# A change to a kernel

A Trainium2 kernel in raw Bass. Each change is traced through the code before it is run; then its result is given, and at the end why.

## The inputs

From the reference program:

~~~python
kernel_name = 'mk_xattn_ffn_d1_seqx_r4_3314e6'
~~~

The reference program's inputs, by name, type and shape:

~~~text
x: float32 [4, 512, 256]
ctx_1024: float32 [4, 1024, 256]
L0_xattn_cos: float32 [1024, 32]
L0_xattn_sin: float32 [1024, 32]
L0_xattn_ln_lat_g: float32 [256]
L0_xattn_ln_lat_b: float32 [256]
L0_xattn_ln_ctx_g: float32 [256]
L0_xattn_ln_ctx_b: float32 [256]
L0_xattn_Wq: float32 [256, 1024]
L0_xattn_Wkv: float32 [256, 2048]
L0_xattn_Wo: float32 [1024, 256]
L0_xattn_bo: float32 [256]
L0_ffn_expert_sel: float32 [16, 256]
L0_ffn_keys: float32 [16, 256, 128]
L0_ffn_values: float32 [16, 128, 256]
~~~

## The kernel

This version passes the check below. Parts that the changes do not touch are left out, as marked.

~~~python
from contextlib import ExitStack
import concourse.bass as bass
from concourse import mybir
F32 = mybir.dt.float32
F32R = mybir.dt.float32r
ALU = mybir.AluOpType
ACT = mybir.ActivationFunctionType
P = 128
DMA = 16
B, NQ, D = 4, 512, 256
S = 1024
HEADS, DH = 16, 64
INNER = HEADS * DH
KT = D // P
PAIRS = HEADS // 2
NPAIR = B * PAIRS
STEPS = 8
ALL = B * NQ
EXPERTS, HID = 16, 128
CHUNKS = ALL // 512
PER = 512 // P
# ... lines 22 to 26 left out
LAG = 2
POOL_STEPS = (2, 4, 6)
DVE_STEPS = (0, 1, 3, 5, 7)
def wait(eng, sem, value):
    if isinstance(value, int) and value <= 0:
        return
    eng.wait_ge(sem, value)
def raw(t):
    return t[:].bitcast(F32)
class Shared:
    pass
def shared_state(nc, st):
    def sb(name, shape, dt=F32):
        return st.enter_context(nc.sbuf_tensor(name, shape, dt))
    def sem(name):
        return st.enter_context(nc.semaphore(name))
    sh = Shared()
    sh.yT = sb("yT", [P, 2, ALL])
    sh.ident = sb("ident", [P, P])
    sh.x2_head = sb("x2_head", [P, PER, D])
    sh.xT_hi = sb("xT_hi", [P, 2, KT, NQ], F32R)
    sh.xT_lo = sb("xT_lo", [P, 2, KT, NQ], F32R)
    sh.wide_hi = sb("wide_hi", [P, 2, KT, S], F32R)
    sh.wide_lo = sb("wide_lo", [P, 2, KT, S], F32R)
    sh.sel_w = sb("sel_w", [P, KT, EXPERTS])
    sh.sel_hi = sb("sel_hi", [P, KT, P], F32R)
    sh.sel_lo = sb("sel_lo", [P, KT, P], F32R)
    sh.gate = sb("gate", [EXPERTS, 512])
    sh.o_raw = sb("o_raw", [P, NQ])
    sh.den = sb("den", [P, NQ])
    sh.o_hi = sb("o_hi", [P, NQ], F32R)
    sh.o_lo = sb("o_lo", [P, NQ], F32R)
    sh.w_hi1 = sb("w_hi1", [P, WC], F32R)
    sh.w_lo1 = sb("w_lo1", [P, WC], F32R)
    sh.k32 = sb("k32", [P, S])
    sh.w_raw = sb("w_raw", [P, WC])
# ... lines 63 to 69 stand in the diff
    sh.w_split = sem("w_split")
    sh.y_projected = sem("y_projected")
    sh.y_added = sem("y_added")
    sh.logits_ready = sem("logits_ready")
    sh.gate_exp = sem("gate_exp")
    sh.gate_plus = sem("gate_plus")
    sh.gate_ready = sem("gate_ready")
    sh.gate_stored = sem("gate_stored")
    sh.key_split = sem("key_split")
    sh.first_gates = sem("first_gates")
    sh.first_values = sem("first_values")
    return sh
def product(pe, out, terms, start=True, stop=True):
    for i, (lhsT, rhs) in enumerate(terms):
        mm = pe.matmul(out, lhsT, rhs, start=start and i == 0, stop=stop and i == len(terms) - 1)
    return mm
def project_y(pe, sh, n, mt, w_hi, w_lo):
    if mt == 0:
        wait(pe, sh.o_split, n + 1)
        if isinstance(n, int) and n >= NPAIR - 3:
            wait(pe, sh.w_split, n + 3)
# ... lines 91 to 103 stand in the diff
    dve.tensor_copy(sh.o_hi[:], sh.o_raw[:]).then_inc(sh.o_hi_done, 1)
    wait(dve, sh.o_hi_done, n + 1)
    dve.tensor_tensor(sh.o_lo[:], sh.o_raw[:], sh.o_hi[:], ALU.subtract).then_inc(sh.o_split, 1)
def add_y(dve, sh, n, mt):
    wait(dve, sh.y_projected, 2 * n + 1 + mt)
    wait(dve, sh.y_added, 2 * n - 1 + mt)
    acc = sh.yT[:, mt, bass.ds((n // PAIRS) * NQ, NQ)]
    dve.tensor_tensor(acc, sh.job_ps[mt][:], acc, ALU.add).then_inc(sh.y_added, 1)
def logits(pe, sh, rhs_hi, rhs_lo):
    terms = []
    for k in range(KT):
        terms += [(sh.sel_hi[:, k, :], rhs_hi(k)), (sh.sel_hi[:, k, :], rhs_lo(k)), (sh.sel_lo[:, k, :], rhs_hi(k))]
    product(pe, sh.job_ps[0][:], terms).then_inc(sh.logits_ready, 1)
def exp_gate(act, sh, c):
    wait(act, sh.logits_ready, c + 1)
    wait(act, sh.gate_stored, DMA * c)
    act.activation(sh.gate[:], sh.job_ps[0][0:EXPERTS, :], ACT.Exp, scale=-1.0).then_inc(sh.gate_exp, 1)
def invert_gate(dve, sh, c, half):
    if half == 0:
        wait(dve, sh.gate_exp, c + 1)
        dve.tensor_scalar(sh.gate[:], sh.gate[:], 1.0, None, ALU.add).then_inc(sh.gate_plus, 1)
        wait(dve, sh.gate_plus, c + 1)
    part = sh.gate[:, 256 * half:256 * half + 256]
    dve.reciprocal(part, part).then_inc(sh.gate_ready, 1)
def store_gates(sp, sh, sel_dram, c):
# ... lines 129 to 135 stand in the diff
        def psum(name, shape):
            return st.enter_context(nc.psum_tensor(name, shape, F32))
        def sem(name):
            return st.enter_context(nc.semaphore(name))
        yT, ident, job_ps, x2_head = sh.yT, sh.ident, sh.job_ps, sh.x2_head
        xT_hi, xT_lo, ctxT_hi, ctxT_lo = sh.xT_hi, sh.xT_lo, sh.wide_hi, sh.wide_lo
        o_raw, den, k32, w_raw = sh.o_raw, sh.den, sh.k32, sh.w_raw
        ident_ready, o_evac, o_split, w_split = sh.ident_ready, sh.o_evac, sh.o_split, sh.w_split
        y_projected, y_added = sh.y_projected, sh.y_added
        cos_sb = sb("cos_sb", [P, S])
        sin_sb = sb("sin_sb", [P, S])
        col_sb = sb("col_sb", [P, 10])
        ctx_raw = [sb(f"ctx_raw{i}", [P, D]) for i in range(2)]
        x_raw = [sb(f"x_raw{i}", [64, D]) for i in range(2)]
        bn_c = sb("bn_c", [P, 6])
        bn_x = sb("bn_x", [64, 6])
        mv_c = [sb(f"mv_c{i}", [P, 2]) for i in range(2)]
        mv_x = [sb(f"mv_x{i}", [64, 2]) for i in range(2)]
        var_sb = [sb(f"var_sb{i}", [P, 2]) for i in range(2)]
        rstd_sb = [sb(f"rstd_sb{i}", [P, 2]) for i in range(2)]
        power = sb("power", [P, 2])
        carry_pool = sb("carry_pool", [P, 2])
        carry_dve = sb("carry_dve", [P, 1])
        carry_act = sb("carry_act", [P, 1])
        ctx_n = sb("ctx_n", [P, D])
        x_n = sb("x_n", [64, D])
        ctx_t32 = sb("ctx_t32", [P, KT, P])
        x_t32 = sb("x_t32", [P, KT, 64])
        bn_h = sb("bn_h", [P, PER, 6])
        mv_h = sb("mv_h", [P, PER, 2])
        var_h = sb("var_h", [P, PER])
        rstd_h = sb("rstd_h", [P, PER])
        w_hi = [sb("w_hi0", [P, WC], F32R), sh.w_hi1]
        w_lo = [sb("w_lo0", [P, WC], F32R), sh.w_lo1]
        k_swap = sb("k_swap", [P, S])
        k_stack = [[sb(f"k_stack{i}{h}", [P, S], F32R) for h in range(2)] for i in range(2)]
        q_hi = sb("q_hi", [P, NQ], F32R)
        q_lo = sb("q_lo", [P, NQ], F32R)
        q_hh = [sb(f"q_hh{h}", [P, NQ], F32R) for h in range(2)]
        q_ll = [sb(f"q_ll{h}", [P, NQ], F32R) for h in range(2)]
        vT32 = sb("vT32", [P, S])
        v_hi = [sb(f"v_hi{i}", [P, S // P * 3 * DH], F32R) for i in range(2)]
        v_lo = [sb(f"v_lo{i}", [P, S // P * 3 * DH], F32R) for i in range(2)]
        probs = [sb(f"probs{i}", [P, 2, NQ]) for i in range(2)]
        p_hi = [sb(f"p_hi{i}", [P, 2, NQ], F32R) for i in range(2)]
        p_lo = [sb(f"p_lo{i}", [P, 2, NQ], F32R) for i in range(2)]
        score_ps = [psum(f"score_ps{i}", [P, 2, NQ]) for i in range(2)]
        o_ps = [psum(f"o_ps{h}", [P, NQ]) for h in range(2)]
# ... lines 184 to 244 left out
        def v_part(v, tiles):
            return v[:, tiles.start * 3 * DH:tiles.stop * 3 * DH].rearrange("p (t a d) -> p t a d", a=3, d=DH)[:, :, 0:3:2, :]
# ... lines 247 to 261 left out
        first_xn = [den[0:64, i * D:(i + 1) * D] for i in range(2)]
# ... lines 263 to 269 left out
        def _(sp):
            def load_tile(t):
                slot = t % 2 if isinstance(t, int) else t_slot[0]
                tt = t % (B * STEPS)
                sp.dma_start(ctx_raw[slot][:], ctx_in[bass.ds(tt * P, P), :]).then_inc(tile_loaded[slot], DMA)
                sp.dma_start(x_raw[slot][:], x[bass.ds(tt * 64, 64), :]).then_inc(tile_loaded[slot], DMA)
            t_slot = [0]
            def load_weights(w, has_wo=True):
                wait(sp, w_split, w)
                p = w % PAIRS
                for which, src, off in ((0, Wq, 0), (1, Wkv, 0), (2, Wkv, INNER)):
# ... lines 281 to 284 left out
                    ).then_inc(w_loaded, DMA)
                pw = (w + PAIRS - 2) % PAIRS
                sp.dma_start(w_raw[:, 3 * KT * P:], Wo[bass.ds(pw * P, P), :]).then_inc(w_loaded, DMA)
            def swap_k(p):
                wait(sp, k_evac, 2 * p + 2)
                wait(sp, k_roped, p)
                for q in range(4):
                    a, b = 32 * q, 32 * (q ^ 1)
                    sp.dma_start(k_swap[a:a + 32, :], k32[b:b + 32, :]).then_inc(k_swapped, DMA)
            def stack_q(p, h):
                wait(sp, scores_ready, STEPS * (p - 1) + 4 * (h + 1))
                src = slice(DH * h, DH * h + DH)
                for half in range(2):
                    dst = slice(DH * half, DH * half + DH)
                    sp.dma_start(raw(q_hh[h])[dst, :], raw(q_hi)[src, :]).then_inc(q_stacked[h], DMA)
                    sp.dma_start(raw(q_ll[h])[dst, :], raw(q_lo)[src, :]).then_inc(q_stacked[h], DMA)
            def load_rows(i):
                sp.dma_start(rows_c[i], ctx_in[512 * i:512 * (i + 1), :].rearrange("(t p) d -> p t d", p=P)
                             ).then_inc(rows_loaded[i], DMA)
                sp.dma_start(rows_x[i], x[256 * i:256 * (i + 1), :].rearrange("(t p) d -> p t d", p=64)
                             ).then_inc(rows_loaded[i], DMA)
            load_rows(0)
            sp.dma_start(col_sb[:], cols).then_inc(cols_loaded, DMA)
            load_weights(0)
            load_rows(1)
            for q in range(4):
                rows = slice(32 * q, 32 * q + 32)
                sp.dma_start(cos_sb[rows, :], cosT).then_inc(consts_loaded, DMA)
                sp.dma_start(sin_sb[rows, :], sinT).then_inc(consts_loaded, DMA)
            load_tile(8)
            load_tile(9)
            load_weights(1)
            swap_k(0)
            sp.wait_ge(q_split, 1)
            stack_q(0, 0)
            stack_q(0, 1)
# ... lines 321 to 338 stand in the diff
            for k in range(KT):
                sp.dma_start(sh.sel_w[:, k, :], selT[k * P:(k + 1) * P, :]).then_inc(head_loaded, DMA)
            with sp.Fori(1, NPAIR // 2 - 1) as m:
# ... lines 342 to 347 stand in the diff
                k, e = lot // 2, 8 * (lot % 2)
                sp.dma_start(key_raw[lot][:].rearrange("p (e h) -> p e h", h=HID),
                             keys[e:e + 8, k * P:(k + 1) * P, :].rearrange("e d h -> d e h")).then_inc(keys_loaded, DMA)
            sp.wait_ge(w_split, NPAIR + 2)
            sp.dma_start(w_raw[:].rearrange("p (e d) -> p e d", d=D),
                         values[0:4, :, :].rearrange("e h d -> h e d")).then_inc(sh.first_values, DMA)
            store_gates(sp, sh, sel_dram, 0)
            sp.wait_ge(sh.gate_stored, DMA)
            sp.wait_ge(k_split, 2 * NPAIR)
            sp.dma_start(k32[:], sel_dram[0, 0:2, :].rearrange("e n -> (e n)").partition_broadcast(P)
                         ).then_inc(sh.first_gates, DMA)
        @block.gpsimd
        def _(pool):
            pool.memset(ident[:], 0.0).then_inc(ident_zero, 1)
            pool.wait_ge(ident_zero, 1)
            pool.affine_select(out=ident[:], in_=ident[:], compare_op=ALU.not_equal, fill=1.0, base=0,
                               pattern=[[-1, P]], channel_multiplier=1).then_inc(ident_ready, 1)
            def rstd(t, slot):
                wait(pool, stats_ready, 2 * t + 2)
                wait(pool, normed, 2 * (t - 1))
                pool.tensor_tensor(rstd_sb[slot][:], var_sb[slot][:], power[:], ALU.pow).then_inc(rstd_ready, 1)
            def split_first(t):
                pool.wait_ge(tile_hi, 2 * t + 2)
                bp, cs = t // STEPS, t % STEPS
                c_at, x_at = slice(cs * P, cs * P + P), slice(cs * 64, cs * 64 + 64)
                pool.tensor_tensor(ctxT_lo[:, bp, :, c_at], first_ct[t % 2], ctxT_hi[:, bp, :, c_at],
                                   ALU.subtract).then_inc(tile_split, 1)
                pool.tensor_tensor(xT_lo[:, bp, :, x_at], first_xt[t % 2], xT_hi[:, bp, :, x_at],
                                   ALU.subtract).then_inc(tile_split, 1)
            def split_tile(t):
                wait(pool, affine_done, 4 * t + 4)
                wait(pool, v_projected, 2 * (t - STEPS))
                bp = (t // STEPS) % 2
                cs = t % STEPS
                c_hi = ctxT_hi[:, bass.ds(bp, 1), :, bass.ds(cs * P, P)]
                c_lo = ctxT_lo[:, bass.ds(bp, 1), :, bass.ds(cs * P, P)]
# ... lines 384 to 418 left out
            for v, fill in ((v_hi, 1.0), (v_lo, 0.0)):
                for i in range(2):
                    middle = raw(v[i]).rearrange("p (t a d) -> p t a d", a=3, d=DH)[:, :, 1, :]
# ... lines 422 to 438 left out
            def iteration(n, par, project, prep):
                if prep:
                    rstd(n + FIRST_TILES, par)
                split_probs(n, 2)
                if project:
                    rope_times(n + 1)
                round_weights(n + 2, par)
                split_probs(n, 4)
                round_rest(n + 2, par)
                split_weights(n + 2, par)
                split_probs(n, 6)
                if prep:
                    split_tile(n + FIRST_TILES)
            iteration(0, 0, True, True)
            iteration(1, 1, True, True)
            with pool.Fori(1, NPAIR // 2 - 1) as m:
                iteration(2 * m, 0, True, True)
                iteration(2 * m + 1, 1, True, True)
            n = NPAIR - 2
# ... lines 458 to 461 left out
            def head_norm(t):
# ... lines 463 to 465 left out
                pool.wait_ge(tile_loaded[0], 2 * DMA * ((NPAIR - 2 + FIRST_TILES) // 2 - 3))
# ... lines 467 to 475 left out
            n = NPAIR - 1
# ... lines 477 to 484 left out
        def _(pe):
# ... lines 486 to 491 left out
            def ctx_cols(t, p, half):
                return lambda k: t[:, bass.ds((p // PAIRS) % 2, 1), k, bass.ds(half * 512, 512)]
# ... lines 494 to 503 left out
            def project_k(p, par, half):
                if half == 0:
                    wait(pe, tile_split, 2 * (p + STEPS))
                    wait(pe, w_split, p + 1)
                wait(pe, y_added, 2 * (p - 2) - 1 + half)
                if isinstance(p, int) and p <= 2:
                    wait(pe, v_split, 2 * p - 1 + half)
                product(pe, job_ps[half][:], split_terms(par, 1, ctx_cols(ctxT_hi, p, half), ctx_cols(ctxT_lo, p, half))
# ... lines 512 to 516 left out
            def project_v(p, par, half):
                if half == 0:
                    wait(pe, q_split, p + 1)
                product(pe, job_ps[half][:], split_terms(par, 2, ctx_cols(ctxT_hi, p, half), ctx_cols(ctxT_lo, p, half))
                        ).then_inc(v_projected, 1)
            def turn_v(p, half):
                if half == 0:
                    wait(pe, v_evac, 2 * p + 2)
                for j in range(4):
                    tr = pe.transpose(job_ps[half][:, j * P:(j + 1) * P],
                                      vT32[:, (4 * half + j) * P:(4 * half + j + 1) * P], ident[:])
                tr.then_inc(v_turned, 1)
            def scores(n, s, par):
# ... lines 530 to 535 left out
                for j in range(2):
                    tile = 2 * (s % 4) + j
                    keys = k_stack[par][h][:, tile * P:(tile + 1) * P]
                    mm = product(pe, score_ps[s % 2][:, j, :], [(keys, q_hh[h][:]), (keys, q_ll[h][:])])
                mm.then_inc(scores_ready, 1)
            def attend(n, s, par):
# ... lines 542 to 546 left out
                if s % 4 == 0:
                    wait(pe, o_evac[h], 2 * n)
                wait_split(pe, n, s)
                for j in range(2):
                    tile = 2 * (s % 4) + j
                    at = tile * 3 * DH + DH * h
# ... lines 553 to 567 left out
            def first_product(which, half, done):
# ... lines 569 to 571 left out
                else:
                    cols_ = lambda t: lambda k: t[:, 0, k, half * 512:(half + 1) * 512]
                    terms = split_terms(0, which, cols_(ctxT_hi), cols_(ctxT_lo))
                product(pe, job_ps[half][:], terms).then_inc(done, 1)
# ... lines 576 to 608 left out
            def iteration(n, par, project, prep, first=False, head=False):
                nxt = 1 - par
                for s in range(STEPS):
                    scores(n, s, par)
                    if project:
# ... lines 614 to 617 left out
                        if s == 3:
                            if prep:
# ... lines 620 to 622 left out
                        if s == 4:
                            if head:
                                pe.wait_ge(head_added, 1)
                            if prep:
# ... lines 627 to 630 left out
                    if head:
                        if project and s == 3:
                            pe.wait_ge(k_evac, 2 * n + 4)
                            head_turn_y(0)
                        if not project and s == 0:
                            pe.wait_ge(y_added, 2 * (n - 1))
                            head_turn_y(2)
                        if not project and s == 1:
                            head_turn_x(0)
                        if not project and s == 3:
                            pe.wait_ge(head_added, 2)
                            head_turn_x(2)
                        if not project and s == 5:
# ... lines 644 to 646 left out
                    if s == 7 and not first:
                        if not project:
                            pe.wait_ge(sh.gate_exp, 1)
                        if project:
# ... lines 651 to 654 left out
                    elif not first:
                        attend(n - 1, s - LAG + STEPS, nxt)
                    if s == 7 and not first:
                        if project:
                            wait(pe, v_split, 2 * n + 4)
                        project_y(pe, sh, n - 1, 1, w_hi[nxt], w_lo[nxt])
            iteration(0, 0, True, True, first=True)
            iteration(1, 1, True, True)
            with pe.Fori(1, NPAIR // 2 - 1) as m:
                iteration(2 * m, 0, True, True)
                iteration(2 * m + 1, 1, True, True)
            iteration(NPAIR - 2, 0, True, False, head=True)
            iteration(NPAIR - 1, 1, False, False, head=True)
            for s in range(STEPS - LAG, STEPS):
                attend(NPAIR - 1, s, 1)
        @block.scalar
        def _(act):
# ... lines 672 to 680 left out
            def evac_k(p, half):
                wait(act, k_projected, 2 * p + 1 + half)
                wait(act, k_split, 2 * p)
                act.copy(k32[:, half * 512:(half + 1) * 512], job_ps[half][:]).then_inc(k_evac, 1)
# ... lines 685 to 689 left out
            def evac_v(p, half):
                wait(act, v_projected, 2 * p + 1 + half)
                wait(act, v_turned, 2 * p)
                act.copy(vT32[:, half * 512:(half + 1) * 512], job_ps[half][:]).then_inc(v_evac, 1)
            def round_v(p, par, half):
                wait(act, v_turned, 2 * p + 1 + half)
                wait(act, pv_done, STEPS * (p - 1))
                act.copy(v_part(v_hi[par], slice(4 * half, 4 * half + 4)),
                         job_ps[half][:].rearrange("p (t a d) -> p t a d", t=4, a=2)).then_inc(v_hi_done, 1)
            def round_k(p, par, h):
                wait(act, k_roped, p + 1)
                wait(act, scores_ready, STEPS * (p - 1))
                rows = slice(DH * h, DH * h + DH)
                act.copy(k_stack[par][h][rows, :], k32[rows, :]).then_inc(k_hi_done, 1)
            def exp(n, s):
# ... lines 705 to 707 left out
                act.activation(probs[s % 2][:], score_ps[s % 2][:], ACT.Exp, scale=DH ** -0.5).then_inc(exp_done, 1)
# ... lines 709 to 713 left out
            def evac_o(n, h):
                wait(act, pv_done, STEPS * n + 4 * h + 4)
                wait(act, o_split, n)
                dst = slice(DH * h, DH * h + DH)
                other = slice(DH * (1 - h), DH * (1 - h) + DH)
                act.copy(o_raw[dst, :], o_ps[h][dst, :]).then_inc(o_evac[h], 1)
                act.copy(den[dst, :], o_ps[h][other, :]).then_inc(o_evac[h], 1)
# ... lines 721 to 759 left out
            def head_round(t):
                act.wait_ge(tile_split, 2 * (NPAIR - 2 + FIRST_TILES))
# ... lines 762 to 764 left out
            def round_keys(lot):
                act.wait_ge(tile_split, 2 * (NPAIR - 2 + FIRST_TILES))
                act.wait_ge(keys_loaded, 4 * DMA)
                act.copy(lot_part(ctxT_hi, lot), key_raw[lot][:]).then_inc(key_hi_done, 1)
            def iteration(n, par, project, prep, first=False, head=False):
                for s in range(STEPS):
                    exp(n, s)
                    if project:
                        if s < 2:
                            evac_k(n + 1, s)
                        if s == 2:
                            round_q(n + 1)
                        if s == 3:
                            if prep:
                                affine(n + FIRST_TILES)
                            evac_v(n + 1, 0)
                        if s == 4:
                            evac_v(n + 1, 1)
                        if s in (5, 6):
                            round_v(n + 1, 1 - par, s - 5)
                            round_k(n + 1, 1 - par, s - 5)
                    if s == 2 and not first:
                        evac_o(n - 1, 1)
                    if head:
                        if s in (1, 3):
                            head_round(s - 1)
                        if s == 5:
                            exp_gate(act, sh, 0)
                        if s >= 4:
                            round_keys(s - 4)
                    if s == 7:
                        evac_o(n, 0)
                    round_probs(n, s)
            iteration(0, 0, True, True, first=True)
            iteration(1, 1, True, True)
            with act.Fori(1, NPAIR // 2 - 1) as m:
                iteration(2 * m, 0, True, True)
                iteration(2 * m + 1, 1, True, True)
            iteration(NPAIR - 2, 0, True, False)
            iteration(NPAIR - 1, 1, False, False, head=True)
            evac_o(NPAIR - 1, 1)
        @block.vector
        def _(dve):
# ... lines 808 to 859 left out
            def split_k(p, par, h):
                wait(dve, k_hi_done, 2 * p + 1 + h)
                rows = slice(DH * h, DH * h + DH)
                other = slice(DH * (1 - h), DH * (1 - h) + DH)
                dve.tensor_tensor(k_stack[par][h][other, :], k32[rows, :], k_stack[par][h][rows, :],
                                  ALU.subtract).then_inc(k_split, 1)
            def split_v(p, par, half):
                wait(dve, v_hi_done, 2 * p + 1 + half)
                tiles = slice(4 * half, 4 * half + 4)
                dve.tensor_tensor(v_part(v_lo[par], tiles), job_ps[half][:].rearrange("p (t a d) -> p t a d", t=4, a=2),
# ... lines 870 to 919 left out
                dve.tensor_tensor(rows, job_ps[1][:].rearrange("p (i d) -> p i d", i=2), rows,
                                  ALU.add).then_inc(head_added, 1)
                dve.wait_ge(head_added, t // 2 + 1)
                for i in (t, t + 1):
                    dve.bn_stats(bn_h[:, i, :], x2_head[:, i, :]).then_inc(head_bn, 1)
                for i in (t, t + 1):
                    dve.wait_ge(head_bn, i + 1)
                    dve.bn_aggr(mv_h[:, i, :], bn_h[:, i, :]).then_inc(head_aggregated, 1)
                for i in (t, t + 1):
                    dve.wait_ge(head_aggregated, i + 1)
                    dve.tensor_scalar(var_h[:, i:i + 1], mv_h[:, i, 1:2], EPS, None, ALU.add).then_inc(head_stats, 1)
            def head_split_x(t):
                dve.wait_ge(head_hi, t // 2 + 1)
                at = slice(t * P, (t + 2) * P)
                dve.tensor_tensor(xT_lo[:, 0, :, at], job_ps[t // 2][:].rearrange("p (k n) -> p k n", k=KT),
                                  xT_hi[:, 0, :, at], ALU.subtract).then_inc(head_split, 1)
            def split_keys(lot):
                dve.wait_ge(key_hi_done, lot + 1)
                dve.tensor_tensor(lot_part(ctxT_lo, lot), key_raw[lot][:], lot_part(ctxT_hi, lot),
                                  ALU.subtract).then_inc(sh.key_split, 1)
            def iteration(n, par, project, prep, first=False, head=False):
                for s in range(STEPS):
                    clip(n, s)
                    if head:
                        if project and s == 1:
                            split_sel()
                        if project and s == 3:
                            head_rows(0)
                        if not project and s == 0:
                            head_rows(2)
                        if not project and s in (2, 4):
                            head_split_x(s - 2)
                    if s == 0 and prep:
                        stats(n + FIRST_TILES, par)
                    if s == 1 and prep:
# ... lines 955 to 967 stand in the diff
                    if s == 6 and project:
# ... lines 969 to 976 stand in the diff
                        split_k(n + 1, 1 - par, 1)
            iteration(0, 0, True, True, first=True)
            iteration(1, 1, True, True)
            with dve.Fori(1, NPAIR // 2 - 1) as m:
                iteration(2 * m, 0, True, True)
                iteration(2 * m + 1, 1, True, True)
            iteration(NPAIR - 2, 0, True, False, head=True)
# ... lines 984 to 990 stand in the diff
        def psum(name, shape):
            return st.enter_context(nc.psum_tensor(name, shape, F32))
        def sem(name):
            return st.enter_context(nc.semaphore(name))
        TILES = ALL // P
        ARING = 4
        FLAG = 3
        GROUP = 4
        FIRST_SHIFT = 2
        EVAC_AT, LOGITS_AT, TURN_OUT_AT, LAST_Y_AT = FLAG, 9, 12, 14
        yT, ident, turn_ps = sh.yT, sh.ident, sh.job_ps
        xT_hi, xT_lo, key_hi, key_lo = sh.xT_hi, sh.xT_lo, sh.wide_hi, sh.wide_lo
        logits_ready, gate_exp, gate_stored = sh.logits_ready, sh.gate_exp, sh.gate_stored
        x2 = sb("x2", [P, TILES, D])
        y_tile = sb("y_tile", [P, 2, 512])
        val_raw = sb("val_raw", [P, 8, D])
        val_hi = sb("val_hi", [P, EXPERTS, D], F32R)
        val_lo = sb("val_lo", [P, EXPERTS, D], F32R)
        bn = sb("bn2", [P, 6])
        mv = [sb(f"mv2{i}", [P, 2]) for i in range(2)]
        var_eps = [sb(f"var_eps{i}", [P, 1]) for i in range(2)]
        rstd = [sb(f"rstd2{i}", [P, 1]) for i in range(2)]
        power = sb("power2", [P, 1])
        carry = sb("carry2", [P, 2])
        spare = sb("spare", [P, 1])
        x_n = [sb(f"x_n2{i}", [P, D]) for i in range(2)]
        sel_all = [sb(f"sel_all{i}", [P, GROUP * 512]) for i in range(2)]
        act32 = [sb(f"act32{i}", [P, 512]) for i in range(ARING)]
        act_hi = [sb(f"act_hi{i}", [P, 512], F32R) for i in range(ARING)]
        act_lo = [sb(f"act_lo{i}", [P, 512], F32R) for i in range(ARING)]
        outT = sb("outT", [P, 2, 512])
        x_out = [sb(f"x_out{i}", [P, 2, D]) for i in range(2)]
        h_ps = [psum(f"h_ps{i}", [P, 512]) for i in range(ARING)]
        out_ps = [psum(f"out_ps{i}", [P, 512]) for i in range(2)]
        power_ready = sem("power_ready2")
# ... lines 1026 to 1036 left out
        stats_ready = sem("stats_ready2")
        rstd_ready = sem("rstd_ready2")
        normed = sem("normed2")
        x_turned = sem("x_turned")
        x_hi_done = sem("x_hi_done")
        x_split = sem("x_split")
        sel_loaded = [sem(f"sel_loaded{i}") for i in range(2)]
        h_ready = sem("h_ready")
        gated = sem("gated")
        act_hi_done = sem("act_hi_done")
        act_split = sem("act_split")
        summed = sem("summed")
        out_evac = sem("out_evac")
        out_turned = sem("out_turned")
        def added_before(c):
            return 0 if isinstance(c, int) and c == 0 else 6 * c - 2
        def lot_part(t, lot):
            return t[:, 4 * lot:4 * lot + 4, :]
        def values_of(lot):
            if lot in (0, 3):
                return sh.w_raw[:].rearrange("p (e d) -> p e d", d=D)
            return val_raw[:, 4 * lot - 4:4 * lot, :]
        block = st.enter_context(nc.Block())
        @block.sync
        def _(sp):
            def copy_y(c):
                wait(sp, y_turned, PER * (c - 1))
                sp.dma_start(y_tile[:], yT[:, :, bass.ds(c * 512, 512)]).then_inc(y_copied, DMA)
            def load_gates(c, q, slot):
                wait(sp, gated, GROUP * (EXPERTS // GROUP * c + q - 1))
                src = sel_dram[bass.ds(c, 1), GROUP * q:GROUP * q + GROUP, :].rearrange("a e n -> a (e n)")
                sp.dma_start(sel_all[slot][:], src[0, :].partition_broadcast(P)).then_inc(sel_loaded[slot], DMA)
            def store(c, first_sum):
                for i in range(2):
                    wait(sp, added, first_sum + i)
                    sp.dma_start(out[bass.ds(c * 512 + i * 256, 256), :].rearrange("(t p) d -> p t d", p=P),
# ... lines 1073 to 1081 stand in the diff
                sp.dma_start(values_of(lot),
                             values[4 * lot:4 * lot + 4, :, :].rearrange("e h d -> h e d")
                             ).then_inc(val_loaded[lot - 1], DMA)
            sp.dma_start(x2[:, 0:PER, :], sh.x2_head[:]).then_inc(x_moved, DMA)
            for q in range(2, CHUNKS):
                sp.dma_start(x2[:, PER * q:PER * (q + 1), :],
                             x[512 * q:512 * (q + 1), :].rearrange("(t p) d -> p t d", p=P)).then_inc(x_moved, DMA)
            def chunk(c, first=False, last=False, copy=True):
                load_gates(c, 2, 0)
                load_gates(c, 3, 1)
                if not last:
                    if copy:
                        copy_y(c + 2)
                    store_gates(sp, sh, sel_dram, c + 1)
                    wait(sp, gate_stored, DMA * (c + 2))
                    load_gates(c + 1, 0, 0)
                if not first:
                    store(c - 1, added_before(c) + 1 + (0 if last else PER))
                if not last:
                    load_gates(c + 1, 1, 1)
            chunk(0, first=True)
            sp.wait_ge(sh.y_added, 2 * NPAIR)
            with sp.Fori(1, CHUNKS - 2) as c:
                chunk(c)
            chunk(CHUNKS - 2, copy=False)
            chunk(CHUNKS - 1, last=True)
            store(CHUNKS - 1, added_before(CHUNKS - 1) + 3)
            sp.wait_ge(x_moved, DMA * (3 + 2 * CHUNKS))
        @block.gpsimd
        def _(pool):
            pool.memset(power[:], -0.5).then_inc(power_ready, 1)
            pool.wait_ge(power_ready, 1)
            def invert_std(t, slot):
                wait(pool, stats_ready, t + 1)
                wait(pool, normed, t - 1)
                pool.tensor_tensor(rstd[slot][:], var_eps[slot][:], power[:], ALU.pow).then_inc(rstd_ready, 1)
            def split_values(lot):
# ... lines 1119 to 1125 left out
            def chunk(c, first=False, last=False):
                for e in range(EXPERTS):
                    split_act(EXPERTS * c + e, e)
                    a = e - (FIRST_SHIFT if first else 0)
                    if not last and a % 2 == 0 and 0 <= a < 2 * PER:
                        invert_std(PER * c + a // 2, a // 2 % 2)
                    if first and e % 3 == 0 and e < 12:
                        split_values(e // 3)
            chunk(0, first=True)
# ... lines 1135 to 1138 left out
        def _(pe):
# ... lines 1140 to 1183 left out
            def chunk(c, first=False, last=False):
                for e in range(EXPERTS):
                    g = EXPERTS * c + e
                    expert_in(c, g, e)
                    a = e - (FIRST_SHIFT if first else 0)
# ... lines 1189 to 1200 left out
                    if e == TURN_OUT_AT and not first:
# ... lines 1202 to 1207 left out
                    if first and e == LAST_Y_AT:
                        pe.wait_ge(gate_exp, 2)
                        pe.wait_ge(x_split, PER)
                        for mt in range(2):
                            project_y(pe, sh, NPAIR - 1, mt, sh.w_hi1, sh.w_lo1)
                    if first and e >= FLAG and (e - FLAG) % 4 == 0:
# ... lines 1214 to 1216 left out
                    elif not first:
                        expert_out(c - 1, g - FLAG, e - FLAG + EXPERTS)
            chunk(0, first=True)
            pe.wait_ge(sh.y_added, 2 * NPAIR)
# ... lines 1221 to 1228 left out
        def _(act):
# ... lines 1230 to 1244 left out
            def chunk(c, first=False, last=False):
                for e in range(EXPERTS):
                    if e == EVAC_AT and not first:
                        evac_out(c - 1)
                    if first and e % 3 == 0 and e < 12:
                        round_values(e // 3)
                    a = e - (FIRST_SHIFT if first else 0)
# ... lines 1252 to 1257 left out
            chunk(0, first=True)
# ... lines 1259 to 1263 left out
        def _(dve):
            def residual(t, slot):
                wait(dve, y_turned, t + 1)
                row = x2[:, bass.ds(t + PER, 1), :].rearrange("p a d -> p (a d)")
                dve.tensor_tensor(row, turn_ps[0][:, 0:D], row, ALU.add).then_inc(added, 1)
            def stats(t, slot, count):
# ... lines 1270 to 1272 left out
                row = x2[:, bass.ds(t + PER, 1), :].rearrange("p a d -> p (a d)")
                dve.bn_stats(bn[:], row).then_inc(bn_done, 1)
# ... lines 1275 to 1279 left out
            def normalize(t, slot):
                wait(dve, rstd_ready, t + 1)
                wait(dve, x_turned, t - 1)
                row = x2[:, bass.ds(t + PER, 1), :].rearrange("p a d -> p (a d)")
                dve.tensor_scalar(x_n[slot][:], row, mv[slot][:, 0:1], rstd[slot][:],
# ... lines 1285 to 1294 left out
                g = EXPERTS * c + e
                wait(dve, h_ready, g + 1)
                q = e // GROUP
                first_two = isinstance(c, int) and c == 0 and e < 2
                if first_two:
                    dve.wait_ge(sh.first_gates, DMA)
                elif e % GROUP == 0 or (e == 2 and isinstance(c, int) and c == 0):
                    wait(dve, sel_loaded[q % 2], DMA * (2 * c + q // 2 + 1))
                wait(dve, act_split, g - ARING + 1)
                at = (e % GROUP) * 512
                gates = sh.k32 if first_two else sel_all[q % 2]
                dve.scalar_tensor_tensor(out=act32[e % ARING][:], in0=h_ps[e % ARING][:], scalar=0.0,
                                         in1=gates[:, at:at + 512], op0=ALU.max, op1=ALU.mult
                                         ).then_inc(gated, 1)
            def add_out(c, i):
                wait(dve, out_turned, 2 * c + i + 1)
                wait(dve, x_moved, DMA * (3 + 2 * c))
                dve.tensor_tensor(x_out[i][:], turn_ps[1 - i][:].rearrange("p (t d) -> p t d", d=D),
                                  x2[:, bass.ds(c * PER + 2 * i, 2), :], ALU.add).then_inc(added, 1)
            def chunk(c, first=False, last=False):
                for e in range(EXPERTS):
                    gate_h(c, e)
                    a = e - (FIRST_SHIFT if first else 0)
                    t, j = PER * c + a // 2, a // 2
                    if a == 0 and not last:
                        if first:
                            dve.wait_ge(x1_loaded, DMA)
                        else:
                            dve.wait_ge(x_moved, 3 * DMA)
                    if not last:
                        if a % 2 == 0 and 0 <= a < 2 * PER:
                            residual(t, j % 2)
                            stats(t, j % 2, added_before(c) + j + 1)
                        if a % 2 == 1 and 0 <= a < 2 * PER:
                            normalize(t, j % 2)
                        if a % 2 == 0 and 0 < a <= 2 * PER:
# ... lines 1331 to 1338 stand in the diff
                        add_y(dve, sh, NPAIR - 1, 0)
                        add_y(dve, sh, NPAIR - 1, 1)
                    if e in (TURN_OUT_AT, TURN_OUT_AT + 1) and not first:
                        add_out(c - 1, e - TURN_OUT_AT)
            chunk(0, first=True)
            with dve.Fori(1, CHUNKS - 1) as c:
                chunk(c)
# ... lines 1346 to 1356 stand in the diff
    import numpy as np
    import concourse.bacc as bacc
    from concourse.bass_utils import run_bass_kernel_spmd
    vectors = [L0_xattn_ln_lat_g, L0_xattn_ln_lat_b, L0_xattn_ln_ctx_g, L0_xattn_ln_ctx_b, L0_xattn_bo]
    cols = np.concatenate([np.asarray(v).reshape(KT, P) for v in vectors], axis=0).T
    arrays = {
        "x": np.asarray(x).reshape(ALL, D),
        "ctx": np.asarray(ctx_1024).reshape(B * S, D),
        "cosT": np.asarray(L0_xattn_cos).T,
        "sinT": np.asarray(L0_xattn_sin).T,
        "cols": cols,
        "Wq": L0_xattn_Wq,
        "Wkv": L0_xattn_Wkv,
        "Wo": L0_xattn_Wo,
        "selT": np.asarray(L0_ffn_expert_sel).T,
        "keys": L0_ffn_keys,
        "values": L0_ffn_values,
    }
    arrays = {name: np.ascontiguousarray(a) for name, a in arrays.items()}
    nc = bacc.Bacc("TRN2", target_bir_lowering=False, num_devices=1)
    ins = [nc.dram_tensor(name, a.shape, mybir.dt.from_np(a.dtype), kind="ExternalInput").ap()
# ... lines 1378 to 1383 stand in the diff
~~~

## The check

Each version is built for the chip and then run in the instruction-level simulator with its race detector on. The run must end, and the outputs must be finite and agree with the reference within bounds. A version can fail by a data race, a semaphore race, a deadlock, NaN or inf, wrong values, a read of memory that it has not written, or a refusal by the build. The simulator fills memory that was never written with NaN and refuses most reads of bytes that still belong to an earlier tile.

## Change 1, to the kernel above

~~~diff
--- before.py
+++ after.py
@@ -63,7 +63,11 @@
     sh.job_ps = [st.enter_context(nc.psum_tensor(f"job_ps{i}", [P, 512], F32)) for i in range(2)]
     sh.o_evac = [sem("o_evac_a"), sem("o_evac_b")]
     sh.ident_ready = sem("ident_ready")
+    sh.den_rows = sb("den_rows", [P, NQ // DH])
+    sh.den_turned = sem("den_turned")
     sh.den_inv = sem("den_inv")
+    sh.inv_stored = sem("inv_stored")
+    sh.inv_spread = sem("inv_spread")
     sh.o_scaled = sem("o_scaled")
     sh.o_hi_done = sem("o_hi_done")
     sh.o_split = sem("o_split")
@@ -91,13 +95,27 @@
     at = 3 * KT * P + mt * P
     hi, lo = w_hi[:, at:at + P], w_lo[:, at:at + P]
     product(pe, sh.job_ps[mt][:], [(hi, sh.o_hi[:]), (hi, sh.o_lo[:]), (lo, sh.o_hi[:])]).then_inc(sh.y_projected, 1)
-def invert_den(dve, sh, n, half):
+def turn_den(sp, sh, n):
     for h in range(2):
-        wait(dve, sh.o_evac[h], 2 * n + 2)
-    part = sh.den[:, 256 * half:256 * half + 256]
-    dve.reciprocal(part, part).then_inc(sh.den_inv, 1)
+        wait(sp, sh.o_evac[h], 2 * n + 2)
+        wait(sp, sh.inv_stored, DMA * n)
+        row = sh.den[DH * h:DH * h + 1, :].rearrange("a (p j) -> a p j", p=DH)
+        sp.dma_start(sh.den_rows[DH * h:DH * h + DH, :].rearrange("(a p) j -> a p j", a=1), row
+                     ).then_inc(sh.den_turned, DMA)
+def invert_den(dve, sh, n):
+    wait(dve, sh.den_turned, 2 * DMA * (n + 1))
+    dve.reciprocal(sh.den_rows[:], sh.den_rows[:]).then_inc(sh.den_inv, 1)
+def store_inv(sp, sh, inv_dram, n):
+    wait(sp, sh.den_inv, n + 1)
+    wait(sp, sh.inv_spread, 2 * DMA * n)
+    sp.dma_start(inv_dram.rearrange("h (p j) -> (h p) j", p=DH), sh.den_rows[:]).then_inc(sh.inv_stored, DMA)
+def spread_inv(sp, sh, inv_dram, n):
+    wait(sp, sh.inv_stored, DMA * (n + 1))
+    for h in range(2):
+        sp.dma_start(sh.den[DH * h:DH * h + DH, :], inv_dram[h, :].partition_broadcast(DH)
+                     ).then_inc(sh.inv_spread, DMA)
 def split_o(dve, sh, n):
-    wait(dve, sh.den_inv, 2 * n + 2)
+    wait(dve, sh.inv_spread, 2 * DMA * (n + 1))
     dve.tensor_tensor(sh.o_raw[:], sh.o_raw[:], sh.den[:], ALU.mult).then_inc(sh.o_scaled, 1)
     wait(dve, sh.o_scaled, n + 1)
     wait(dve, sh.y_projected, 2 * n)
@@ -129,7 +147,7 @@
     wait(sp, sh.gate_ready, 2 * c + 2)
     dst = sel_dram[bass.ds(c, 1), :, :].rearrange("a e n -> (a e) n")
     sp.dma_start(dst, sh.gate[:]).then_inc(sh.gate_stored, DMA)
-def attention_phase(nc, sh, x, ctx_in, cosT, sinT, cols, Wq, Wkv, Wo, selT, keys, values, sel_dram):
+def attention_phase(nc, sh, x, ctx_in, cosT, sinT, cols, Wq, Wkv, Wo, selT, keys, values, sel_dram, inv_dram):
     with ExitStack() as st:
         def sb(name, shape, dt=F32):
             return st.enter_context(nc.sbuf_tensor(name, shape, dt))
@@ -321,18 +339,26 @@
             sp.wait_ge(normed, 2 * 9)
             load_tile(FIRST_TILES)
             load_weights(2)
-            def iteration(n, par, project, prep):
+            def iteration(n, par, project, prep, first=False):
                 if project:
                     swap_k(n + 1)
+                if not first:
+                    turn_den(sp, sh, n - 1)
+                if project:
                     wait(sp, q_split, n + 2)
                 if prep:
                     t_slot[0] = 1 - par
                     load_tile(n + FIRST_TILES + 1)
+                if not first:
+                    store_inv(sp, sh, inv_dram, n - 1)
                 if project:
                     stack_q(n + 1, 0)
+                if not first:
+                    spread_inv(sp, sh, inv_dram, n - 1)
+                if project:
                     load_weights(n + 3)
                     stack_q(n + 1, 1)
-            iteration(0, 0, True, True)
+            iteration(0, 0, True, True, first=True)
             iteration(1, 1, True, True)
             sp.wait_ge(tile_split, 2 * FIRST_TILES)
             sp.dma_start(x2_head[:], x[0:512, :].rearrange("(t p) d -> p t d", p=P)).then_inc(head_loaded, DMA)
@@ -342,6 +368,7 @@
                 iteration(2 * m, 0, True, True)
                 iteration(2 * m + 1, 1, True, True)
             iteration(NPAIR - 2, 0, True, False)
+            iteration(NPAIR - 1, 1, False, False)
             sp.wait_ge(k_roped, NPAIR)
             sp.wait_ge(v_turned, 2 * NPAIR)
             for lot in range(4):
@@ -955,13 +982,13 @@
                         normalize(n + FIRST_TILES, par)
                     if s == 2 and project:
                         split_q(n + 1)
-                    if s in (2, 3) and not first:
-                        invert_den(dve, sh, n - 1, s - 2)
+                    if s == 3 and not first:
+                        invert_den(dve, sh, n - 1)
                     if s == 4 and project:
                         rope_times(n + 1)
                     if s == 4 and project:
                         rope_add(n + 1)
-                    if s == 5 and not first:
+                    if s == 6 and not first:
                         split_o(dve, sh, n - 1)
                     if s in (5, 6) and project:
                         split_v(n + 1, 1 - par, s - 5)
@@ -969,8 +996,9 @@
                         split_k(n + 1, 1 - par, 0)
                     if s >= 6 and head and not project:
                         invert_gate(dve, sh, 0, s - 6)
-                    if s in (6, 7) and not first:
-                        add_y(dve, sh, n - 1, s - 6)
+                    if s == 7 and not first:
+                        add_y(dve, sh, n - 1, 0)
+                        add_y(dve, sh, n - 1, 1)
                     if s in DVE_STEPS:
                         split_probs(n, s)
                     if s == 7 and project:
@@ -984,7 +1012,7 @@
             iteration(NPAIR - 1, 1, False, False, head=True)
             split_keys(1)
             split_keys(3)
-def ffn_phase(nc, sh, x, values, sel_dram, out):
+def ffn_phase(nc, sh, x, values, sel_dram, inv_dram, out):
     with ExitStack() as st:
         def sb(name, shape, dt=F32):
             return st.enter_context(nc.sbuf_tensor(name, shape, dt))
@@ -1073,9 +1101,12 @@
                                  x_out[i][:]).then_inc(x_moved, DMA)
             load_gates(0, 0, 0)
             sp.dma_start(y_tile[:], yT[:, :, 512:1024]).then_inc(y_copied, DMA)
+            turn_den(sp, sh, NPAIR - 1)
             sp.dma_start(x2[:, PER:2 * PER, :],
                          x[512:1024, :].rearrange("(t p) d -> p t d", p=P)).then_inc(x1_loaded, DMA)
             load_gates(0, 1, 1)
+            store_inv(sp, sh, inv_dram, NPAIR - 1)
+            spread_inv(sp, sh, inv_dram, NPAIR - 1)
             for lot in range(1, 4):
                 if lot == 3:
                     sp.wait_ge(val_split, 1)
@@ -1331,8 +1362,8 @@
                             split_x(t - 1, c + 1, j - 1)
                         if a in (LOGITS_AT + 1, LOGITS_AT + 2):
                             invert_gate(dve, sh, c + 1, a - LOGITS_AT - 1)
-                    if first and e in (4, 6):
-                        invert_den(dve, sh, NPAIR - 1, e // 2 - 2)
+                    if first and e == 4:
+                        invert_den(dve, sh, NPAIR - 1)
                     if first and e == 8:
                         split_o(dve, sh, NPAIR - 1)
                     if first and e == LAST_Y_AT:
@@ -1346,11 +1377,11 @@
             chunk(CHUNKS - 1, last=True)
             for i in range(2):
                 add_out(CHUNKS - 1, i)
-def build(nc, x, ctx_in, cosT, sinT, cols, Wq, Wkv, Wo, selT, keys, values, out, sel_dram):
+def build(nc, x, ctx_in, cosT, sinT, cols, Wq, Wkv, Wo, selT, keys, values, out, sel_dram, inv_dram):
     with ExitStack() as st:
         sh = shared_state(nc, st)
-        attention_phase(nc, sh, x, ctx_in, cosT, sinT, cols, Wq, Wkv, Wo, selT, keys, values, sel_dram)
-        ffn_phase(nc, sh, x, values, sel_dram, out)
+        attention_phase(nc, sh, x, ctx_in, cosT, sinT, cols, Wq, Wkv, Wo, selT, keys, values, sel_dram, inv_dram)
+        ffn_phase(nc, sh, x, values, sel_dram, inv_dram, out)
 def kernel(x, ctx_1024, L0_xattn_cos, L0_xattn_sin, L0_xattn_ln_lat_g, L0_xattn_ln_lat_b, L0_xattn_ln_ctx_g,
            L0_xattn_ln_ctx_b, L0_xattn_Wq, L0_xattn_Wkv, L0_xattn_Wo, L0_xattn_bo, L0_ffn_expert_sel,
            L0_ffn_keys, L0_ffn_values):
@@ -1378,6 +1409,7 @@
            for name, a in arrays.items()]
     out = nc.dram_tensor("out", (ALL, D), F32, kind="ExternalOutput").ap()
     sel_dram = nc.dram_tensor("sel_dram", (CHUNKS, EXPERTS, 512), F32, kind="Internal").ap()
-    build(nc, *ins, out, sel_dram)
+    inv_dram = nc.dram_tensor("inv_dram", (2, NQ), F32, kind="Internal").ap()
+    build(nc, *ins, out, sel_dram, inv_dram)
     r = run_bass_kernel_spmd(nc, [arrays], core_ids=[0])
     return r.results[0]["out"].reshape(B, NQ, D)
~~~

### Trace

1. The diff, hunk by hunk.
- Shared state: new SBUF `den_rows` [128, 8] fp32; new semaphores `den_turned`, `inv_stored`, `inv_spread`.
- `invert_den` is replaced by `turn_den` (SP), `invert_den` (DVE), `store_inv` (SP) and `spread_inv` (SP). `split_o` now waits on `inv_spread`.
- `attention_phase` takes `inv_dram`.
- SP `iteration` gains `first` and the three new calls; a call for NPAIR-1 is added.
- DVE `iteration`: one `invert_den` at s 3, `split_o` at s 6, both `add_y` at s 7.
- `ffn_phase` SP: `turn_den`, `store_inv`, `spread_inv` for pair 31, ahead of the loop that loads value lots 1 to 3.
- FFN DVE: one `invert_den` at e 4.
- `build` and `kernel`: DRAM `inv_dram` (2, 512).

2. Values and shapes. The middle third of `v_hi` is filled with 1.0, so `o_ps[h][other, :]` holds the same denominator in all 64 rows, and one row per head is enough. 512 = 64 * 8, so row `DH * h` becomes 64 partitions of 8. `store_inv` views `inv_dram` as [(h p), 8], so partition 64h+p goes back to columns 8p..8p+7 of row h. `spread_inv` broadcasts row h to 64 partitions. The order of elements is restored. Growth is 32 bytes per partition.

3. The destination view `"(a p) j -> a p j", a=1` puts a dimension of one before the partition dimension. The Trainium skill (DMA) warns that a non-leading dimension stepping partitions mis-addresses. Whether a leading dimension of count 1 is dropped before the instruction is formed is not printed. This stays a risk for the data, not a certain fault.

4. Is `den` or `den_rows` raced? For pair n, `turn_den` waits `o_evac[h]` 2n+2, which covers both ACT copies of each head. DVE waits `den_turned` 32(n+1), the full count. `store_inv` waits `den_inv` n+1; `spread_inv` waits `inv_stored` 16(n+1) before it writes `den`. `split_o` waits `inv_spread` 32(n+1). The next `evac_o` waits `o_split` n before it overwrites `den`. The next `turn_den` waits `inv_stored`, so the store has read `den_rows`. The next `store_inv` waits `inv_spread` 32n, so `inv_dram` has been read. Every reuse is ordered.

5. Can one wait be met by a later round's increments? Turns for pair n+1 follow `den_inv` n+1, which follows DVE's wait on `den_turned`. Spreads for n+1 follow `den_inv` n+2, issued by DVE after its `split_o(n)` wait. No round mixes with the next.

6. Attention, n = 1. SP: `swap_k(2)`, then `turn_den(0)` waits `o_evac` 2, and ACT supplies head 1 at s 2. `q_split` 3 comes at DVE s 2. `store_inv(0)` waits `den_inv` 1 from DVE s 3, which needs only the turn already issued. `stack_q(2, 0)` waits `scores_ready` 12, reached at PE s 3, and `spread_inv(0)` precedes the weight wait. DVE s 6 is then satisfied. A middle trip, n = 10, has the same order. `add_y(.., 0)` moving to s 7 delays `y_added` 2n-1; the next `project_k` asks for it only afterwards.

7. Attention, n = 31. SP now passes `turn_den(30)`, `store_inv(30)` and `spread_inv(30)` before the key loads. ACT first needs keys at s 4 (`round_keys(0)`). `den_inv` 31 comes from DVE s 3, which needs ACT up to s 3 only, and ACT's `evac_o(30, 1)` is at s 2. So keys are loaded in time and no cycle exists here.

8. FFN start. SP order is now: `load_gates(0, 0, 0)`, the `y_tile` copy, `turn_den(31)`, x rows, `load_gates(0, 1, 1)`, `store_inv(31)`, `spread_inv(31)`, then value lots 1, 2, 3. `store_inv(31)` waits `den_inv` 32. Previously nothing in this queue waited on DVE before lot 1. Which engines need lot 1 before DVE gives `den_inv` 32?

9. DVE supplies `den_inv` 32 in `if first and e == 4`. In the same trip, before it, a = 4 - 2 = 2, so `gate_h(0, 4)`, `residual(1, 1)`, `stats(1, 1, ..)` and `split_x(t - 1, c + 1, j - 1)` = `split_x(0, 1, 0)` run. `gate_h(0, 4)` needs `act_split` 1 and slot 1 of the gates, both available. `split_x(0, ..)` computes the low part of tile 0 and so needs the high part rounded by ACT (`x_hi_done`).

10. ACT in the first chunk runs `if first and e % 3 == 0 and e < 12: round_values(e // 3)`. At e = 0 it takes lot 0, from `first_values`. At e = 3 it takes lot 1, whose bytes are `val_raw[:, 0:4, :]`, written only by the SP load that increments `val_loaded[0]`. That call stands before ACT's tile work of the same trip. ACT executes in order, so at e = 3 it stops until lot 1 is loaded.

11. Where does ACT round tile 0? Its lines are left out. The tile is normalized by DVE at a = 1, that is e = 3, then turned by PE. ACT's rounding belongs at a of 1 or 2, thus e of 3 or 4, after `round_values(1)`. Only a placement at e ≤ 2, ahead of DVE's normalization trip, would avoid this.

12. The chain: ACT e 3 waits lot 1; SP issues lot 1 after `store_inv(31)`; that waits `den_inv` 32; DVE gives it at e 4 after `split_x(0)`; `split_x(0)` waits for ACT's rounding, behind ACT e 3. Does anything break it? `val_loaded[0]` has no other incrementer printed, and `den_inv` is at 31 after attention, from 31 calls (pairs 0 to 30). Pool's `split_values(1)` at e = 3 stands behind the same load. Nothing breaks the ring.

13. Before the change, `den_inv` was waited on only by DVE, so the ring is new. Attention traces clean; the odd destination view of step 3 is only a possible fault. The ring in the FFN's first chunk holds on every schedule, given ACT's rounding at e ≥ 3. The forecast is a deadlock at the start of the FFN, with SP, ACT and DVE waiting on each other.

Verdict before the run: it deadlocks (chance of passing: 14 in 100).

### Result

The version was refused by the build.

~~~text
AssertionError: Cannot rearrange SBTensorHandle or PSumTensorHandle across different partitions
  line 287, in attention_phase: @block.sync
  line 362, in _: iteration(1, 1, True, True)
  line 346, in iteration: turn_den(sp, sh, n - 1)
  line 103, in turn_den: sp.dma_start(sh.den_rows[DH * h:DH * h + DH, :].rearrange("(a p) j -> a p j", a=1), row
~~~

## Trying a fix

The build refuses the destination view in `turn_den`: `"(a p) j -> a p j", a=1` splits the partition axis of `den_rows` into two dimensions. Step 3 doubted this line, but only for its data. The first call, for n - 1 = 0, stops the build. The source view [1, 64, 8] keeps its partition axis whole; folding it to [64, 8] would cross partitions too. A repair must move each row of 512 to 64 partitions without regrouping an SBUF partition axis. Passing through `inv_dram` does so, since DRAM may be regrouped freely, and `store_inv` already uses that view. The load must wait for both row stores: three DMAs a pair, 48 counts. The ring of steps 8 to 12 also remains, so the last `store_inv` must follow the value lots.

~~~diff
--- before.py
+++ after.py
@@ -96,13 +96,14 @@
     hi, lo = w_hi[:, at:at + P], w_lo[:, at:at + P]
     product(pe, sh.job_ps[mt][:], [(hi, sh.o_hi[:]), (hi, sh.o_lo[:]), (lo, sh.o_hi[:])]).then_inc(sh.y_projected, 1)
-def turn_den(sp, sh, n):
+def turn_den(sp, sh, inv_dram, n):
+    wait(sp, sh.inv_stored, DMA * n)
+    wait(sp, sh.inv_spread, 2 * DMA * n)
     for h in range(2):
         wait(sp, sh.o_evac[h], 2 * n + 2)
-        wait(sp, sh.inv_stored, DMA * n)
-        row = sh.den[DH * h:DH * h + 1, :].rearrange("a (p j) -> a p j", p=DH)
-        sp.dma_start(sh.den_rows[DH * h:DH * h + DH, :].rearrange("(a p) j -> a p j", a=1), row
-                     ).then_inc(sh.den_turned, DMA)
+        sp.dma_start(inv_dram[h:h + 1, :], sh.den[DH * h:DH * h + 1, :]).then_inc(sh.den_turned, DMA)
+    wait(sp, sh.den_turned, 3 * DMA * n + 2 * DMA)
+    sp.dma_start(sh.den_rows[:], inv_dram.rearrange("h (p j) -> (h p) j", p=DH)).then_inc(sh.den_turned, DMA)
 def invert_den(dve, sh, n):
-    wait(dve, sh.den_turned, 2 * DMA * (n + 1))
+    wait(dve, sh.den_turned, 3 * DMA * (n + 1))
     dve.reciprocal(sh.den_rows[:], sh.den_rows[:]).then_inc(sh.den_inv, 1)
 def store_inv(sp, sh, inv_dram, n):
@@ -344,5 +345,5 @@
                     swap_k(n + 1)
                 if not first:
-                    turn_den(sp, sh, n - 1)
+                    turn_den(sp, sh, inv_dram, n - 1)
                 if project:
                     wait(sp, q_split, n + 2)
@@ -1102,10 +1103,8 @@
             load_gates(0, 0, 0)
             sp.dma_start(y_tile[:], yT[:, :, 512:1024]).then_inc(y_copied, DMA)
-            turn_den(sp, sh, NPAIR - 1)
+            turn_den(sp, sh, inv_dram, NPAIR - 1)
             sp.dma_start(x2[:, PER:2 * PER, :],
                          x[512:1024, :].rearrange("(t p) d -> p t d", p=P)).then_inc(x1_loaded, DMA)
             load_gates(0, 1, 1)
-            store_inv(sp, sh, inv_dram, NPAIR - 1)
-            spread_inv(sp, sh, inv_dram, NPAIR - 1)
             for lot in range(1, 4):
                 if lot == 3:
@@ -1114,4 +1113,6 @@
                              values[4 * lot:4 * lot + 4, :, :].rearrange("e h d -> h e d")
                              ).then_inc(val_loaded[lot - 1], DMA)
+            store_inv(sp, sh, inv_dram, NPAIR - 1)
+            spread_inv(sp, sh, inv_dram, NPAIR - 1)
             sp.dma_start(x2[:, 0:PER, :], sh.x2_head[:]).then_inc(x_moved, DMA)
             for q in range(2, CHUNKS):
~~~

No SBUF view regroups partitions now, and both sides of each DMA have equal shapes. `den_turned` counts 48 a pair, its two row stores awaited before the load. `inv_dram` is rewritten only after `den_inv`, and next after `inv_spread`. In the FFN the lots precede the wait for `den_inv` 32, which opens the ring; gates for e 8 need only DVE's e 4. Left-out waits in either phase are the main risk, so passing is likely but not sure. Chance of passing: 76 in 100.

The patched version passed the check.

The run confirms that the patch cures the refusal; it was not run on a chip. The direct turn is given up for a DRAM trip, with an SP wait between. The `inv_spread` wait in `turn_den` is more order than needed: `o_evac` implies it. "the last `store_inv` must follow the value lots" is too strong: the ring named only lot 1. That ring guesses at ACT's left-out lines, and no run tested the move alone.

## Why change 1 failed

The first dimension of an SBUF tensor is its partitions, and on a raw handle (the message's `SBTensorHandle` or `PSumTensorHandle`) the builder lets no `rearrange` split or regroup it. That `a=1` moves no data does not exempt the view. The rule comes from the message; the Trainium skill (DMA) gives a related one, that an SBUF access pattern takes its partitions from dim 0 only.

Before the change, `invert_den` took the reciprocal in place on `sh.den[:, 256 * half:256 * half + 256]`, a slice of the free dimension, so nothing there regrouped partitions.

On a chip. The build refuses this version, so no program exists and nothing reaches a chip.

The trace in hindsight. Step 3 went wrong. It found the view but took it only as a risk of mis-addressed data, and never asked whether an SBUF handle may have its partition dimension split at all. The name `den_rows`, allocated by `sb`, and the group `(a p)` at the front of the pattern put that question. A build refusal also comes before any run, so step 13 ranked the faults in the wrong order. Its "Attention traces clean" is false, since the build stops in `attention_phase`, and so is its forecast of a deadlock.

The ring of steps 8 to 12 was never run. The patched version moves `store_inv` and `spread_inv` behind the loads of lots 1 to 3, so it lacks that ring. Step 11 placed ACT's rounding without its lines, and step 13 states that placement as its condition, so the ring stays an inference that neither run tests.

Step 4's order of reuse is kept in the patched version, but its full count for DVE's wait on `den_turned` changes from 32(n+1) to 48(n+1), for two row stores and one load. The row stores now also write `inv_dram`; the previous pair's spread is ordered before them through `split_o`, `o_split`, `evac_o` and `o_evac`, besides the explicit wait.

To carry over. When a change adds a `rearrange` on an SBUF or PSUM tensor, check whether its pattern groups or splits the first dimension, even by a factor of 1, before tracing any semaphore.
